# A change to a kernel

A Trainium2 kernel in raw Bass. Each change is traced through the code before it is run; then its result is given, and at the end why.

## The inputs

From the reference program:

~~~python
kernel_name = 'mk_gnn_resnorm_d4_gnn_r64_851eb8'
~~~

The reference program's inputs, by name, type and shape:

~~~text
x: float32 [100000, 128]
src: int32 [50000]
dst: int32 [50000]
edge_attr_20: float32 [50000, 20]
edge_weight: float32 [50000]
L0_gnn_W_self0: float32 [128, 128]
L0_gnn_b_self0: float32 [128]
L0_gnn_W_neigh0: float32 [128, 128]
L0_gnn_W_self1: float32 [128, 128]
L0_gnn_b_self1: float32 [128]
L0_gnn_W_neigh1: float32 [128, 128]
L2_gnn_W_in2f: float32 [128, 128]
L2_gnn_b_in2f: float32 [128]
L2_gnn_W_f1: float32 [128, 20]
L2_gnn_b_f1: float32 [128]
L2_gnn_W_f2: float32 [128, 128]
L2_gnn_b_f2: float32 [128]
L2_gnn_W_o1: float32 [128, 128]
L2_gnn_b_o1: float32 [128]
L2_gnn_W_o2: float32 [128, 128]
L2_gnn_b_o2: float32 [128]
L3_gnn_W: float32 [256, 128]
L3_gnn_b: float32 [128]
~~~

## The kernel

This version passes the check below. Parts that the changes do not touch are left out, as marked.

~~~python
from contextlib import ExitStack
import concourse.bass as bass
from concourse import mybir
P = 128
D = 128
N = 100000
E = 50000
G = 4
S = 7
LANES = P * G
C = S * -(-E // (LANES * S))
MAIN = C // S
TAIL_MAX = E // S + 1
FIELDS = 5
SRC, OUT, CONT, RDEG, DST = range(FIELDS)
PARTS = ((SRC, OUT + 1), (CONT, RDEG + 1), (DST, DST + 1))
E_PAD = LANES * C + C + S * (TAIL_MAX + 1)
NB = 4
BN = P * NB
BATCHES = -(-N // BN)
NP = BATCHES * BN
SN = 4
WITH = BATCHES // C
assert WITH * C == BATCHES
JG = 4
GE = P * JG
JH = JG // 2
HE = P * JH
SG = 4
GROUPS = SG * -(-E // (GE * SG))
RBF = 20
DUMMY = NP
AGG_ROWS = NP + GE + 1
EPS_LN = 1e-5
EPS = 1e-7
ONE_MINUS_SQ = float.fromhex("0x1.fffff8p-1")
F32 = mybir.dt.float32
I32 = mybir.dt.int32
ALU = mybir.AluOpType
ACT = mybir.ActivationFunctionType
AX = mybir.AxisListType.X
RED = bass.bass_isa.ReduceOp
CREDIT = 8
def done(t):
    return t + 1 + CREDIT
def freed(t, k):
    return t + 1 + CREDIT - k
def pipeline(blocks, slots, eng, stages, main=None):
    depth = max(stage[0] for stage in stages)
    every = [stage for stage in stages if len(stage) == 2]
    peel = max(1, -(-depth // slots))
    for s in range(peel * slots):
        for d, f, *_ in stages:
            if s >= d:
                f((s - d) // slots, (s - d) % slots)
    def loop(first, last, stages):
        with eng.Fori(first, last) as b:
            for u in range(slots):
                for d, f, *_ in stages:
                    back = (u - d) // slots
                    f(b + back if back else b, (u - d) % slots)
    if main is not None:
        loop(peel, main, stages)
    loop(peel if main is None else main, blocks, every)
    for s in range(depth):
        for d, f in every:
            if s < d:
                back = (s - d) // slots
                f(blocks + back if back else blocks, (s - d) % slots)
def held(eng, sem, value, hold):
    eng.wait_ge(sem, value)
    eng.sem_inc(hold, 1)
class Steps:
    def __init__(self, eng, sem):
        self.eng, self.sem, self.n = eng, sem, 0
    def do(self, ins):
        ins.then_inc(self.sem, 1)
        self.n += 1
    def settle(self):
        if self.n:
            self.eng.wait_ge(self.sem, self.n)
    def step(self, ins):
        self.do(ins)
        self.settle()
    def restart(self):
        if self.n:
            self.settle()
            self.eng.sem_clear(self.sem)
            self.n = 0
def lanes_of(v, n):
    return v.rearrange("p (g o) -> p g o", o=1).to_broadcast([P, n, D])
def over_rows(v, n):
    return v.rearrange("p (o d) -> p o d", o=1).to_broadcast([P, n, D])
def flat(t):
    return t[:].rearrange("p r d -> p (r d)")
def blocks_of(eng, tail):
    return eng.value_load(tail[0:1, 0:1], min_val=1, max_val=TAIL_MAX + 1) + MAIN
ZC = 2048
def clear_table(eng, table, zeros, cleared):
    line = table.rearrange("n d -> (n d)")
    total, at, count = table.shape[0] * table.shape[1], 0, 0
    while at < total:
        n = min(P * ZC, total - at)
        n -= n % P if n > P else 0
        eng.dma_start(line[at:at + n].rearrange("(p c) -> p c", p=P), zeros[:, 0:n // P]).then_inc(cleared, 16)
        at += n
        count += 1
    return count
def gnn_kernel(nc, a, out):
    x = a["x"]
    with ExitStack() as whole:
        def keep(name, shape, dt=F32):
            return whole.enter_context(nc.sbuf_tensor(name, shape, dt))
        meta = [nc.dram_tensor(f"meta{lo}", [S * (MAIN + TAIL_MAX + 1), P, (hi - lo) * G], I32, kind="Internal").ap()
                for lo, hi in PARTS]
        t_mean, t_part, t_z, x1, x2, x3 = (
            nc.dram_tensor(n, [NP, D], F32, kind="Internal").ap() for n in ("t_mean", "t_part", "t_z", "x1", "x2", "x3"))
        t_agg = nc.dram_tensor("t_agg", [AGG_ROWS, D], F32, kind="Internal").ap()
        zeros = keep("zeros", [P, ZC])
        ident = keep("ident", [P, P])
        consts = keep("consts", [P, 4])
        half, one = consts[:, 2:3], consts[:, 1:2]
        tail = keep("tail", [P, 1], I32)
        w = {n: keep("w_" + n, [P, D]) for n in ("g0", "g1", "g2", "c", "g", "in2f", "f2", "o1", "o2", "h3", "c3")}
        w_f1 = keep("w_f1", [RBF, D])
        col = keep("col", [P, 2])
        biases = keep("biases", [P, 4, D])
        prepare(nc, a, meta, zeros, t_mean, ident, consts, tail, w, w_f1, col, biases)
        mean_pass(nc, meta, tail, x, t_mean, zeros, (t_z, t_agg))
        second_mean_pass(nc, meta, tail, x, t_mean, t_part, t_z, ident, w)
        sage_nodes(nc, t_part, t_z, x1, x2)
        mobius_pass(nc, meta, tail, x1, x2, consts)
        schnet_edges(nc, a, x2, t_agg, ident, w, w_f1, col, biases, half, one)
        schnet_nodes(nc, x2, t_agg, x3, out, ident, w, col, biases[:, 2, :], half)
        last_pass(nc, meta, tail, x3, out, ident, w, biases[:, 3, :], consts)
def prepare(nc, a, meta, zeros, t_mean, ident, consts, tail, w, w_f1, col, biases):
    with ExitStack() as ctx:
        sems = []
        ctx.callback(nc.all_engine_barrier)
        ctx.callback(nc.clear_and_free_semaphores, sems)
        def sb(name, shape, dt=F32):
            return ctx.enter_context(nc.sbuf_tensor(name, shape, dt))
        def sem(name):
            sems.append(nc.alloc_semaphore("pre_" + name))
            return sems[-1]
        raw = {n: sb("raw_" + n, [P, D]) for n in ("s0", "n0", "s0t", "n0t", "s1t", "n1t")}
        bcol = sb("bcol", [P, 1])
        brow0 = sb("brow0", [P, D])
        brow1 = sb("brow1", [P, D])
        bwide = sb("bwide", [P, P])
        tmp = sb("tmp", [P, D])
        dwin = sb("dwin", [P, G, C + 2], I32)
        swin = sb("swin", [P, G, C], I32)
        W = sb("W", [P, G, C + 2])
        NS = sb("NS", [P, G, C + 1])
        SM = sb("SM", [P, G, C + 1])
        V, A, T1, RK, T2 = (sb(n, [P, G, C]) for n in ("V", "A", "T1", "RK", "T2"))
        msb = sb("msb", [P, C, FIELDS, G], I32)
        msf = msb[:].bitcast(F32)
        lanes = sb("lanes", [P, 2, G])
        lead = sb("lead", [P, 2])
        allr = sb("allr", [P, 2])
        tl = sb("tl", [P, 1], I32)
        dwt = sb("dwt", [P, G, S + 2], I32)
# ... lines 165 to 254 left out
        def _(dve):
# ... lines 256 to 259 left out
            def indices(W, NS, SM, V, A, T1, RK, T2, dwin, swin, mi, mf, n, a0, r0, in_tail):
# ... lines 261 to 273 left out
                c.settle()
# ... lines 275 to 279 left out
                c.settle()
                c.step(dve.tensor_scalar(T2[:], RK[:], 1.0, None, ALU.add))
                c.step(dve.reciprocal(m(mf, RDEG), s3(T2, 0, n)))
# ... lines 283 to 290 left out
            c.settle()
# ... lines 292 to 306 left out
            with dve.Fori(0, k_tail) as k:
# ... lines 308 to 310 left out
                c.settle()
# ... lines 312 to 327 left out
def load_meta(sp, mt, meta, b, u, scattered, meta_in, s_hold):
    if not (isinstance(b, int) and b == 0):
# ... lines 330 to 429 left out
        def step(b, u):
            return b * S + u
# ... lines 432 to 557 left out
def norm_factors_begin(dve, c, v, st, mv, arg):
    for j in range(NB):
        c.do(dve.bn_stats(out=st[:, j, :], in_=v[:, j, :]))
    c.settle()
    for j in range(NB):
        c.do(dve.bn_aggr(out=mv[:, j, :], in_=st[:, j, :]))
    c.settle()
    c.do(dve.tensor_scalar(arg[:, 0, :], mv[:, :, 1], EPS_LN, None, ALU.add))
    c.do(dve.tensor_scalar(arg[:, 1, :], mv[:, :, 1], 1.0 + EPS_LN / 4, EPS_LN * EPS_LN / 4, ALU.mult, ALU.add))
    c.settle()
    c.step(dve.reciprocal(arg[:, 2, :], arg[:, 0, :]))
# ... lines 569 to 572 left out
def sage_nodes(nc, t_part, t_z, x1, x2):
    with ExitStack() as ctx:
# ... lines 575 to 599 left out
        def _(act):
# ... lines 601 to 612 left out
            def norm(i, u):
# ... lines 614 to 625 left out
            pipeline(IT, SN, act, [(0, roots), (3, store), (1, norm)])
# ... lines 627 to 653 left out
def mobius_pass(nc, meta, tail, x1, x2, consts):
    with ExitStack() as ctx:
# ... lines 656 to 668 left out
        nrm = [sb(f"nrm{u}", [P, 4, G]) for u in range(S)]
        q = [sb(f"q{u}", [P, 22, G]) for u in range(S)]
        sc = sb("sc", [P, 10, G])
        lg = [sb(f"lg{u}", [P, 5, G]) for u in range(S)]
        st = [sb(f"st{u}", [P, G, 6]) for u in range(S)]
        mv = [sb(f"mv{u}", [P, G, 2]) for u in range(S)]
        rs = [sb(f"rs{u}", [P, 3, G]) for u in range(S)]
        eps_ln, one = consts[:, 0:1], consts[:, 1:2]
        meta_in, gathered, scattered = ([sem(f"{n}{u}") for u in range(S)] for n in ("meta_in", "gathered", "scattered"))
        s_sq, s_ab, s_part, s_msg, s_msq, s_run, s_rsq, s_log, s_arg, s_exp, s_cd, s_vc, s_vpart, s_st, s_rs, s_nb, s_row = (
            sem(k) for k in ("sq", "ab", "part", "msg", "msq", "run", "rsq", "log", "arg", "exp", "cd", "vc", "vpart", "st", "rs",
                             "nb", "row"))
        s_dve, s_act, s_hold = sem("dve"), sem("act"), sem("hold")
        block = ctx.enter_context(nc.Block())
        @block.sync
        def _(sp):
            n = blocks_of(sp, tail)
            pipeline(n, S, sp, [(0, lambda b, u: load_meta(sp, mt, meta, b, u, scattered, meta_in, s_hold))])
            for u in range(S):
                held(sp, scattered[u], n * (16 * G), s_hold)
        @block.gpsimd
        def _(pool):
            def gather(b, u):
                held(pool, meta_in[u], b * 48 + 48, s_hold)
                gather_rows(pool, x1, mt[u], SRC, xs[u], gathered[u])
                gather_rows(pool, x1, mt[u], DST, xd[u], gathered[u])
            def scatter(b, u):
                held(pool, s_row, done(b * S + u), s_hold)
                scatter_rows(pool, x2, mt[u], row[u], scattered[u])
            pipeline(blocks_of(pool, tail), S, pool, [(0, gather), (5, scatter)])
        @block.scalar
        def _(act):
            act.preload_act_table_set("natural_log_exp_and_others")
            c = Steps(act, s_act)
            for s in (s_sq, s_part, s_msq, s_rsq, s_log, s_exp, s_vpart, s_rs, s_row):
                act.sem_inc(s, CREDIT)
            def square(k, src, u):
                for g in range(G):
                    ins = act.activation(junk[:, k, g, :], src[u][:, g, :], ACT.Square, accum_out=nrm[u][:, k, g:g + 1])
                return ins
            def squares(b, u):
                t = b * S + u
                act.wait_ge(gathered[u], b * (32 * G) + 32 * G)
                act.wait_ge(s_nb, freed(t, S))
                act.wait_ge(s_sq, done(t - 1))
                square(0, xs, u)
                square(1, xd, u).then_inc(s_sq, 1)
            def message_part(b, u):
                act.wait_ge(s_ab, done(b * S + u))
                for g in range(G):
                    ins = act.activation(msg[u][:, g, :], xd[u][:, g, :], ACT.Copy, scale=q[u][:, 7, g:g + 1])
                ins.then_inc(s_part, 1)
            def message_square(b, u):
                act.wait_ge(s_msg, done(b * S + u))
                act.wait_ge(s_msq, done(b * S + u - 1))
                square(2, msg, u).then_inc(s_msq, 1)
            def run_square(b, u):
                act.wait_ge(s_run, done(b * S + u))
                act.wait_ge(s_rsq, done(b * S + u - 1))
                square(3, run, u).then_inc(s_rsq, 1)
            def logs(b, u):
                act.wait_ge(s_cd, done(b * S + u))
                c.step(act.activation(lg[u][:, 1, :], lg[u][:, 0, :], ACT.Ln))
                c.step(act.activation(lg[u][:, 2, :], lg[u][:, 1, :], ACT.Exp, scale=0.5))
                c.do(act.activation(lg[u][:, 4, :], lg[u][:, 0, :], ACT.Ln, bias=one, scale=-1.0))
                act.activation(lg[u][:, 3, :], lg[u][:, 2, :], ACT.Ln, bias=one).then_inc(s_log, 1)
                c.restart()
            def exps(b, u):
                act.wait_ge(s_arg, done(b * S + u))
                act.activation(q[u][:, 10, :], q[u][:, 9, :], ACT.Exp).then_inc(s_exp, 1)
            def value_part(b, u):
                act.wait_ge(s_vc, done(b * S + u))
                for g in range(G):
                    ins = act.activation(v[u][:, g, :], run[u][:, g, :], ACT.Copy, scale=q[u][:, 21, g:g + 1])
                ins.then_inc(s_vpart, 1)
            def rstd(b, u):
                act.wait_ge(s_st, done(b * S + u))
                c.step(act.activation(rs[u][:, 0, :], mv[u][:, :, 1], ACT.Ln, bias=eps_ln))
                act.activation(rs[u][:, 1, :], rs[u][:, 0, :], ACT.Exp, scale=-0.5).then_inc(s_rs, 1)
                c.restart()
            def norm(b, u):
                act.wait_ge(s_nb, done(b * S + u))
                act.wait_ge(meta_in[u], b * 48 + 48)
                for g in range(G):
# ... lines 753 to 760 stand in the diff
            c.do(dve.memset(run[S - 1][:], 0.0))
            c.step(dve.memset(nrm[S - 1][:, 3, :], 0.0))
            c.restart()
            for s in (s_ab, s_msg, s_run, s_cd, s_arg, s_st, s_vc, s_nb):
                dve.sem_inc(s, CREDIT)
            ts, tt, stt = dve.tensor_scalar, dve.tensor_tensor, dve.scalar_tensor_tensor
            def message_factors(b, u):
                dve.wait_ge(gathered[u], b * (32 * G) + 32 * G)
                dve.wait_ge(s_row, freed(b * S + u, S))
                k = q[u]
                for g in range(G):
                    c.do(dve.tensor_tensor_reduce(out=prod_m[:, g, :], in0=xs[u][:, g, :], in1=xd[u][:, g, :], scale=1.0,
                                                  scalar=0.0, op0=ALU.mult, op1=ALU.add, accum_out=k[:, 0, g:g + 1]))
                c.settle()
                c.do(ts(k[:, 1, :], k[:, 0, :], -2.0, 1.0, ALU.mult, ALU.add))
                dve.wait_ge(s_sq, done(b * S + u))
                c.step(tt(k[:, 2, :], nrm[u][:, 0, :], nrm[u][:, 1, :], ALU.mult))
                c.step(tt(k[:, 2, :], k[:, 2, :], k[:, 1, :], ALU.add))
                c.do(tt(k[:, 3, :], k[:, 1, :], nrm[u][:, 1, :], ALU.add))
                c.step(ts(k[:, 2, :], k[:, 2, :], EPS, None, ALU.max))
                c.step(dve.reciprocal(k[:, 5, :], k[:, 2, :]))
                c.do(tt(k[:, 6, :], k[:, 3, :], k[:, 5, :], ALU.mult))
                stt(k[:, 7, :], nrm[u][:, 0, :], -1.0, k[:, 5, :], ALU.add, ALU.mult).then_inc(s_ab, 1)
            def messages(b, u):
                c.settle()
                dve.wait_ge(s_part, done(b * S + u))
                for g in range(G):
                    ins = stt(msg[u][:, g, :], xs[u][:, g, :], q[u][:, 6, g:g + 1], msg[u][:, g, :], ALU.mult, ALU.add)
                ins.then_inc(s_msg, 1)
            def scan(b, u):
                t = b * S + u
# ... lines 792 to 803 stand in the diff
                c.do(stt(sc[:, 3, :], sc[:, 2, :], 1.0, m2, ALU.add, ALU.add))
                c.step(stt(sc[:, 5, :], sc[:, 2, :], 1.0, sc[:, 4, :], ALU.add, ALU.add))
                c.step(ts(sc[:, 5, :], sc[:, 5, :], EPS, None, ALU.max))
                c.do(tt(sc[:, 3, :], sc[:, 3, :], cont, ALU.mult))
                c.step(dve.reciprocal(sc[:, 7, :], sc[:, 5, :]))
                c.do(tt(sc[:, 9, :], sc[:, 6, :], sc[:, 7, :], ALU.mult))
                c.step(tt(sc[:, 8, :], sc[:, 3, :], sc[:, 7, :], ALU.mult))
                c.step(tt(prod_s[:], prev[:], lanes_of(sc[:, 8, :], G), ALU.mult))
                for g in range(G):
                    ins = stt(run[u][:, g, :], msg[u][:, g, :], sc[:, 9, g:g + 1], prod_s[:, g, :], ALU.mult, ALU.add)
                ins.then_inc(s_run, 1)
            def clip(b, u):
                dve.wait_ge(s_rsq, done(b * S + u))
                ts(lg[u][:, 0, :], nrm[u][:, 3, :], EPS * EPS, ONE_MINUS_SQ, ALU.max, ALU.min).then_inc(s_cd, 1)
            def arguments(b, u):
                dve.wait_ge(s_log, done(b * S + u))
                k = q[u]
                c.step(stt(k[:, 8, :], lg[u][:, 3, :], 2.0, lg[u][:, 4, :], ALU.mult, ALU.subtract))
# ... lines 822 to 846 stand in the diff
                tt(k[:, 21, :], k[:, 17, :], k[:, 19, :], ALU.mult).then_inc(s_vc, 1)
            def values(b, u):
                k = q[u]
                c.settle()
                c.step(ts(k[:, 20, :], k[:, 20, :], 1.0, None, ALU.add))
                dve.wait_ge(s_vpart, done(b * S + u))
                for g in range(G):
                    c.do(stt(v[u][:, g, :], xd[u][:, g, :], k[:, 20, g:g + 1], v[u][:, g, :], ALU.mult, ALU.add))
                c.settle()
                for g in range(G):
                    c.do(dve.bn_stats(out=st[u][:, g, :], in_=v[u][:, g, :]))
                c.settle()
                for g in range(G):
                    ins = dve.bn_aggr(out=mv[u][:, g, :], in_=st[u][:, g, :])
                ins.then_inc(s_st, 1)
            def bias(b, u):
                dve.wait_ge(s_rs, done(b * S + u))
                stt(rs[u][:, 2, :], mv[u][:, :, 0], -1.0, rs[u][:, 1, :], ALU.mult, ALU.mult).then_inc(s_nb, 1)
                c.restart()
            pipeline(blocks_of(dve, tail), S, dve,
                     [(4, arguments), (1, message_factors), (4, value_factors), (1, messages), (4, values), (3, clip),
                      (2, scan), (4, bias)])
def schnet_edges(nc, a, x2, t_agg, ident, w, w_f1, col, biases, half, one):
    with ExitStack() as ctx:
        sems = []
        ctx.callback(nc.all_engine_barrier)
        ctx.callback(nc.clear_and_free_semaphores, sems)
        def sb(n, shape, dt=F32):
            return ctx.enter_context(nc.sbuf_tensor("se_" + n, shape, dt))
        def sem(n):
            sems.append(nc.alloc_semaphore("se_" + n))
            return sems[-1]
        RG = range(SG)
        ic = [sb(f"ic{u}", [P, 2 * JG], I32) for u in RG]
        wc = [sb(f"wc{u}", [P, JG]) for u in RG]
        ft = [sb(f"ft{u}", [RBF, GE]) for u in RG]
        srow = [sb(f"srow{u}", [P, GE], I32) for u in RG]
        scol = [sb(f"scol{u}", [P, JG]) for u in RG]
        eq = [sb(f"eq{u}", [P, JG, HE]) for u in RG]
        cnt = [sb(f"cnt{u}", [P, JG]) for u in RG]
        idx = [sb(f"idx{u}", [P, JG], I32) for u in RG]
        xg = [sb(f"xg{u}", [P, JG, D]) for u in RG]
        xt = [sb(f"xt{u}", [P, GE]) for u in RG]
        ab = [sb(f"ab{u}", [P, GE]) for u in RG]
        sp_t = [sb(f"sp{u}", [P, GE]) for u in RG]
        bw = [sb(f"bw{u}", [P, JG, D]) for u in RG]
        hb = [sb(f"hb{u}", [P, JG, D]) for u in RG]
        wij = [sb(f"wij{u}", [P, JG, D]) for u in RG]
        msg = [sb(f"msg{u}", [P, JG, D]) for u in RG]
        tot = [sb(f"tot{u}", [P, JG, D]) for u in RG]
        earlier = sb("earlier", [P, JG, HE])
        dummy = sb("dummy", [P, JG])
        dummy_i = sb("dummy_i", [P, JG], I32)
        junk = sb("junk", [P, JG, HE])
        p_t, p_z, p_w, p_h = (ctx.enter_context(nc.psum_tensor(f"se_p{k}", [P, GE], F32)) for k in "tzwh")
        p_s = [ctx.enter_context(nc.psum_tensor(f"se_s{k}", [P, GE], F32)) for k in range(2)]
        cols_in = [sem(f"cols_in{u}") for u in RG]
        rest_in = [sem(f"rest_in{u}") for u in RG]
        gathered = [sem(f"gathered{u}") for u in RG]
        added = [sem(f"added{u}") for u in RG]
        s_tr, s_xt, s_h, s_z, s_ln, s_sp, s_w, s_wij, s_msg, s_eq, s_sum, s_tot, s_idx, s_abs, s_hb = (
            sem(k) for k in ("tr", "xt", "h", "z", "ln", "sp", "w", "wij", "msg", "eq", "sum", "tot", "idx", "abs", "hb"))
        s_dve, s_act, s_pool, s_hold, s_tri = sem("dve"), sem("act"), sem("pool"), sem("hold"), sem("tri")
        IT = GROUPS // SG
        block = ctx.enter_context(nc.Block())
        @block.sync
        def _(sp):
            def load(i, u):
                t = i * SG + u
                if not (isinstance(i, int) and i == 0):
                    held(sp, added[u], i * (16 * JG), s_hold)
                held(sp, s_z, freed(t, SG), s_hold)
                held(sp, s_wij, freed(t, SG), s_hold)
                held(sp, s_eq, freed(t, SG), s_hold)
                held(sp, s_msg, freed(t, SG), s_hold)
                sp.dma_start(ic[u][:], a["e_idx"][bass.ds(t * P, P)]).then_inc(cols_in[u], 16)
                sp.dma_start(wc[u][:], a["e_w"][bass.ds(t * P, P)]).then_inc(rest_in[u], 16)
                sp.dma_start(ft[u][:], a["attr_t"][:, bass.ds(t * GE, GE)]).then_inc(rest_in[u], 16)
                sp.dma_start(srow[u][:], a["src_row"][bass.ds(t, 1)].to_broadcast([P, GE])).then_inc(rest_in[u], 16)
            pipeline(IT, SG, sp, [(0, load)])
# ... lines 927 to 929 left out
        def _(pool):
            c = Steps(pool, s_pool)
            c.step(pool.memset(earlier[:], 1.0))
            for j in range(JG):
                ins = pool.affine_select(out=earlier[:, j, :], in_=earlier[:, j, :], compare_op=ALU.is_gt, fill=0.0,
# ... lines 935 to 944 left out
            def add(i, u, half):
# ... lines 946 to 952 left out
                elif not (isinstance(i, int) and i == 0):
# ... lines 954 to 1033 left out
        def _(dve):
# ... lines 1035 to 1066 left out
            def first(i, u):
# ... lines 1068 to 1073 left out
                c.settle()
# ... lines 1075 to 1088 left out
def schnet_nodes(nc, x2, t_agg, x3, out, ident, w, col, bias_o2, half):
    with ExitStack() as ctx:
# ... lines 1091 to 1158 left out
        def _(act):
# ... lines 1160 to 1183 left out
            def norm(i, u):
# ... lines 1185 to 1195 left out
            pipeline(IT, SN, act, [(2, softplus), (0, copy), (8, norm), (9, store), (6, roots)])
# ... lines 1197 to 1235 left out
def last_pass(nc, meta, tail, x3, out, ident, w, bias3, consts):
    with ExitStack() as ctx:
# ... lines 1238 to 1259 left out
        def step(b, u):
            return b * S + u
# ... lines 1262 to 1298 left out
        def _(act):
# ... lines 1300 to 1314 left out
            def rstd(b, u):
# ... lines 1316 to 1319 left out
            def norm(b, u):
# ... lines 1321 to 1325 left out
            pipeline(blocks_of(act, tail), S, act, [(1, copies), (0, scale), (2, norm), (1, rstd)])
        @block.vector
        def _(dve):
# ... lines 1329 to 1340 left out
            def values(b, u):
# ... lines 1342 to 1349 left out
                c.settle()
# ... lines 1351 to 1410 left out
~~~

## The check

Each version is built for the chip and then run in the instruction-level simulator with its race detector on. The run must end, and the outputs must be finite and agree with the reference within bounds. A version can fail by a data race, a semaphore race, a deadlock, NaN or inf, wrong values, a read of memory that it has not written, or a refusal by the build. The simulator fills memory that was never written with NaN and refuses most reads of bytes that still belong to an earlier tile.

## Change 1, to the kernel above

~~~diff
--- before.py
+++ after.py
@@ -753,8 +753,8 @@
                     ins = act.activation(row[u][:, g, :], v[u][:, g, :], ACT.Identity, bias=rs[u][:, 2, g:g + 1], scale=rs[u][:, 1, g:g + 1])
                 ins.then_inc(s_row, 1)
             pipeline(blocks_of(act, tail), S, act,
-                     [(0, squares), (4, exps), (1, message_part), (4, value_part), (1, message_square), (4, rstd),
-                      (2, run_square), (3, logs), (4, norm)])
+                     [(4, exps), (0, squares), (1, message_part), (4, value_part), (1, message_square), (4, rstd),
+                      (3, logs), (2, run_square), (4, norm)])
         @block.vector
         def _(dve):
             c = Steps(dve, s_dve)
@@ -792,12 +792,13 @@
                 dve.wait_ge(s_msq, done(t))
                 dve.wait_ge(s_run, done(t - 1))
                 prev, cont, m2 = run[u - 1], mf[u][:, CONT, :], nrm[u][:, 2, :]
+                if not (isinstance(b, int) and b == 0 and u == 0):
+                    dve.wait_ge(s_rsq, done(t - 1))
+                c.do(tt(sc[:, 1, :], nrm[u - 1][:, 3, :], cont, ALU.mult))
                 for g in range(G):
                     c.do(dve.tensor_tensor_reduce(out=prod_s[:, g, :], in0=prev[:, g, :], in1=msg[u][:, g, :], scale=1.0,
                                                   scalar=0.0, op0=ALU.mult, op1=ALU.add, accum_out=sc[:, 0, g:g + 1]))
-                if not (isinstance(b, int) and b == 0 and u == 0):
-                    dve.wait_ge(s_rsq, done(t - 1))
-                c.step(tt(sc[:, 1, :], nrm[u - 1][:, 3, :], cont, ALU.mult))
+                c.settle()
                 c.do(ts(sc[:, 6, :], sc[:, 1, :], -1.0, 1.0, ALU.mult, ALU.add))
                 c.do(tt(sc[:, 4, :], sc[:, 1, :], m2, ALU.mult))
                 c.step(stt(sc[:, 2, :], sc[:, 0, :], 2.0, cont, ALU.mult, ALU.mult))
@@ -822,25 +823,29 @@
                 tt(k[:, 9, :], k[:, 8, :], mf[u][:, RDEG, :], ALU.mult).then_inc(s_arg, 1)
             def value_factors(b, u):
                 k = q[u]
+                r2, x2n = nrm[u][:, 3, :], nrm[u][:, 1, :]
+                c.do(dve.reciprocal(k[:, 12, :], lg[u][:, 2, :]))
+                c.do(tt(k[:, 16, :], x2n, r2, ALU.mult))
+                c.do(ts(k[:, 17, :], x2n, -1.0, 1.0, ALU.mult, ALU.add))
                 for g in range(G):
                     c.do(dve.tensor_tensor_reduce(out=prod_v[:, g, :], in0=xd[u][:, g, :], in1=run[u][:, g, :], scale=1.0,
                                                   scalar=0.0, op0=ALU.mult, op1=ALU.add, accum_out=k[:, 11, g:g + 1]))
-                c.do(dve.reciprocal(k[:, 12, :], lg[u][:, 2, :]))
+                c.step(stt(k[:, 12, :], r2, EPS * EPS, k[:, 12, :], ALU.is_gt, ALU.mult))
                 dve.wait_ge(s_exp, done(b * S + u))
                 c.step(ts(k[:, 13, :], k[:, 10, :], 1.0, None, ALU.add))
+                c.do(stt(k[:, 14, :], k[:, 10, :], -1.0, k[:, 12, :], ALU.add, ALU.mult))
                 c.step(dve.reciprocal(k[:, 13, :], k[:, 13, :]))
-                c.step(stt(k[:, 13, :], k[:, 10, :], -1.0, k[:, 13, :], ALU.add, ALU.mult))
-                c.step(tt(k[:, 13, :], k[:, 13, :], k[:, 12, :], ALU.mult))
-                c.step(stt(k[:, 13, :], nrm[u][:, 3, :], EPS * EPS, k[:, 13, :], ALU.is_gt, ALU.mult))
+                c.step(tt(k[:, 13, :], k[:, 14, :], k[:, 13, :], ALU.mult))
                 c.do(tt(k[:, 14, :], k[:, 13, :], k[:, 13, :], ALU.mult))
-                c.step(tt(k[:, 15, :], k[:, 13, :], k[:, 11, :], ALU.mult))
-                c.do(tt(k[:, 14, :], k[:, 14, :], nrm[u][:, 3, :], ALU.mult))
-                c.do(ts(k[:, 17, :], nrm[u][:, 1, :], -1.0, 1.0, ALU.mult, ALU.add))
-                c.step(ts(k[:, 15, :], k[:, 15, :], 2.0, 1.0, ALU.mult, ALU.add))
-                c.do(tt(k[:, 16, :], nrm[u][:, 1, :], k[:, 14, :], ALU.mult))
-                c.do(tt(k[:, 18, :], k[:, 15, :], k[:, 14, :], ALU.add))
-                c.step(tt(k[:, 17, :], k[:, 17, :], k[:, 13, :], ALU.mult))
-                c.step(tt(k[:, 16, :], k[:, 16, :], k[:, 15, :], ALU.add))
+                c.do(stt(k[:, 15, :], k[:, 13, :], 2.0, k[:, 11, :], ALU.mult, ALU.mult))
+                c.settle()
+                c.do(tt(k[:, 16, :], k[:, 16, :], k[:, 14, :], ALU.mult))
+                c.do(tt(k[:, 18, :], r2, k[:, 14, :], ALU.mult))
+                c.settle()
+                c.do(stt(k[:, 16, :], k[:, 15, :], 1.0, k[:, 16, :], ALU.add, ALU.add))
+                c.do(tt(k[:, 17, :], k[:, 17, :], k[:, 13, :], ALU.mult))
+                c.do(stt(k[:, 18, :], k[:, 15, :], 1.0, k[:, 18, :], ALU.add, ALU.add))
+                c.settle()
                 c.step(ts(k[:, 16, :], k[:, 16, :], EPS, None, ALU.max))
                 c.step(dve.reciprocal(k[:, 19, :], k[:, 16, :]))
                 c.do(tt(k[:, 20, :], k[:, 18, :], k[:, 19, :], ALU.mult))
~~~

### Trace

1. Hunks in order.
   - Hunk 1, ACT stage list: `exps` goes ahead of `squares`, and `logs` ahead of `run_square`. It touches gathered[u], s_nb, s_sq, s_arg, s_exp, s_cd, s_log, s_run, s_rsq and the s_act counter.
   - Hunk 2, `scan`: the product into sc[:, 1] and its s_rsq wait go ahead of the four reduces, and a bare `c.settle()` replaces the step.
   - Hunk 3, `value_factors`: rows 12, 16 and 17 of q[u] are written first, the is_gt mask moves onto row 12, row 14 gets the numerator, and rows 15, 16 and 18 are fused. It touches q[u], nrm[u], lg[u], prod_v and s_dve.

2. Can the new ACT order deadlock? At step s ACT runs exps(s-4), squares(s), message_part(s-1), value_part(s-4), message_square(s-1), rstd(s-4), logs(s-3), run_square(s-2), norm(s-4). DVE runs arguments(s-4), message_factors(s-1), value_factors(s-4), messages(s-1), values(s-4), clip(s-3), scan(s-2), bias(s-4).
   - First full trip, s=4: exps(0) waits s_arg 9. arguments(0) waits s_log 9, which logs(0) gave at s=3.
   - message_factors(3) needs s_sq 12, from squares(3) at s=3. value_factors(0) needs s_exp 9, from the first ACT stage of s=4.
   - logs(1) needs s_cd from clip(1), which needs s_rsq from run_square(1) at s=3. scan(2) needs s_msq of 2 and s_rsq of 1, both given at s=3.
   
   Every one of these producers is earlier in the same step or in the previous step.

3. Middle trip, s=20: squares(20) waits s_nb freed(20, 7) = 22, the value after bias(13), which DVE ran at s=17. message_factors(19) waits s_row freed(19, 7) = 21, after norm(12) at s=16. In the epilogue s=0 begins with exps(blocks-1, 3), whose logs ran in the last loop step. No cycle appears.

4. Does moving `logs` disturb s_act? `rstd` ends in `c.restart()`, so n is 0 when `logs` starts. `logs` counts 1, 2, 3, settles at 3 and clears. Nothing between uses `c`. The clear follows the wait for every increment.

5. `scan`: is sc[:, 1] written while something still reads it? Its readers in the previous scan (rows 6, 4) are `do`s followed by steps that settled them. prev's norm nrm[u-1][:, 3] comes from run_square(t-1), and the s_rsq wait for done(t-1) stands before the read. At b=0, u=0 nrm[S-1] row 3 was memset and settled. The reduces write prod_s, last read by the previous run instructions, and `dve.wait_ge(s_run, done(t - 1))` covers those. Rows 0 and 1 are both settled before rows 6, 4 and 2 read them.

6. `value_factors`, sources of the early reads. lg[u][:, 2] is covered by the s_log wait in `arguments` of the same block. nrm row 3 is covered by s_rsq in `clip`, and row 1 by s_sq in `message_factors`. The old contents of rows 16 to 19 belonged to block t-7. Their last unsettled reader there was the row 21 product carrying s_vc, and `values(t-7)` waited s_vpart, which follows s_vc. These writes are ordered.

7. The opening instructions, in issue order:
   - `c.do(dve.reciprocal(k[:, 12, :], lg[u][:, 2, :]))`
   - `c.do(tt(k[:, 16, :], x2n, r2, ALU.mult))`
   - `c.do(ts(k[:, 17, :], x2n, -1.0, 1.0, ALU.mult, ALU.add))`
   - four `c.do` reduces into prod_v and row 11
   - `c.step(stt(k[:, 12, :], r2, EPS * EPS, k[:, 12, :], ALU.is_gt, ALU.mult))`

   Does a wait stand between the reciprocal and the read of row 12? `do` attaches an increment and adds to n without waiting. `step` is `self.do(ins)` followed by `self.settle()`, so its wait comes after the stt. With n0 as the count on entry, the reciprocal brings it to n0+1, rows 16 and 17 to n0+3, the reduces to n0+7 and the stt to n0+8. The first wait is for n0+8, behind the reader. `dve.wait_ge(s_exp, ...)` is later still.

8. Can an earlier wait order this pair? The waits of `arguments` and `message_factors` precede the reciprocal, so they cannot cover its completion. The removed text had the reciprocal as a `do`, then the step on row 13 with its settle, and row 12 was read only in a later product. That settle was the separation. The stt both reads and overwrites the P x G words of row 12, so the read-after-write and the write-after-write are both unwaited.

9. Do the six instructions between serve as order? The Trainium skill's VectorE page says the DRAIN does not make a same-engine read-after-write safe, and that a semaphore is needed in general. It also reports that one intervening DVE op removed the stale read in its measurement. On silicon the value could therefore come out right, but that is a timing observation with no semaphore edge. The kernel's own style waits for such a dependence even across other work: `values` begins with `c.settle()` before it rereads row 20, although `messages` stands between. A race check built on semaphore edges finds none here, in every block from the first.

10. The rest of the hunk. Row 14's numerator reads row 10 after s_exp and row 12 after the row 13 step. Row 13's reciprocal is a step. The product 14 x 13 is a step, then rows 14 and 15 are `do`s and settled. Rows 16 and 18 are settled, and the final forms of 16, 17 and 18 are settled again before the max. No other pair is open.

11. Arithmetic: row 13 is mask times (e-1)/(e+1)/r. Row 15 is 2·f·dot, row 16 becomes 1 + row 15 + x2·r2·f², and row 18 becomes 1 + row 15 + r2·f². These equal the former expressions. Row 12 is finite because the clip keeps the squared norm at EPS·EPS or above. The operands are SBUF fp32 tiles of the existing shapes.

12. Weighing: the ACT reorder and `scan` close. The one fault is the in-place mask on q[u][:, 12, :], issued with its producer unsettled. It is present on every schedule, and the values are likely right otherwise. The forecast is a data race report at the first `value_factors`. The remaining doubt is whether the detector accepts same-engine distance as order.

Verdict before the run: it fails with a data race (chance of passing: 7 in 100).

### Result

The version failed with a data race.

~~~text
RaceCondition: Single-core race (core 0)
READ(mob_q0) without proper synchronization with prior op WRITE(mob_q0) which is DVE instruction #4369, but this READ is only synchronized with DVE instructions through #4366.
Prior Instruction I-6940 : DVE Reciprocal out=[dt.float32@mob_q0_set+48:[[88, 128], [1, 4]]] in=[dt.float32@mob_lg0_set+8:[[20, 128], [1, 4]]]  update:S[mob_dve]++1
Current Instruction I-6947 : DVE TensorScalarPtr out=[dt.float32@mob_q0_set+48:[[88, 128], [1, 4]]] in=[dt.float32@mob_nrm0_set+12:[[16, 128], [1, 4]], 0.000000000000009999999999999998, dt.float32@mob_q0_set+48:[[88, 128], [1, 4]]] op0=AluOpType.is_gt reverse0=False op1=AluOpType.mult reverse1=False apply_transpose=False is_tensor_scalar_addr=False is_scalar_tensor_tensor=True is_tensor_tensor_scan=False negate_second_output=False  update:S[mob_dve]++1
~~~

## Trying a fix

Step 7 found this: I-6940 is the `reciprocal` into row 12 (`mob_q0_set+48` = 12 rows of 4), #4369; I-6947 is the masking `stt` reading it, synchronized only through #4366. The repair must wait for the reciprocal's increment first; a settle there keeps the fused mask.

~~~diff
--- before.py
+++ after.py
@@ -831,4 +831,5 @@
                     c.do(dve.tensor_tensor_reduce(out=prod_v[:, g, :], in0=xd[u][:, g, :], in1=run[u][:, g, :], scale=1.0,
                                                   scalar=0.0, op0=ALU.mult, op1=ALU.add, accum_out=k[:, 11, g:g + 1]))
+                c.settle()
                 c.step(stt(k[:, 12, :], r2, EPS * EPS, k[:, 12, :], ALU.is_gt, ALU.mult))
                 dve.wait_ge(s_exp, done(b * S + u))
~~~

The settle waits for n0+7, which counts the reciprocal at n0+1, so the mask's read and overwrite of row 12 are both ordered. It adds no increment, and every counted instruction is already issued, so it cannot deadlock. Rows 13 to 18 are settled before each reuse, and the new ACT order and `scan` close as well. The small doubt is a second race that the first report hid, or a wrong value. Chance of passing: 93 in 100.

The patched version passed the check.

The run confirms that ordering the reciprocal before the mask lets the whole change through; the patched version was not run on a chip. The patch cures the fault with more order than needed: n0+1 would do, and n0+7 also holds the mask behind rows 16 and 17 and the four reduces. A `c.settle()` ahead of the reduces would wait only for n0+3. The ACT order and `scan` were not tested alone.

## Why change 1 failed

The deciding rule comes from the message and the VectorE page: a same-engine read-after-write on VectorE needs a wait that covers the producer, or an explicit drain. In the first passing kernel, the row 13 step settled the reciprocal before row 12 was read.

On a chip, harm is unlikely: the skill page measured that one intervening DVE op removes the stale read, and six stand here. This exact pair was not run there.

The trace in hindsight. Steps 7 and 8 decided it, and both hold. The message settles step 12's doubt: the detector does not take same-engine distance as order.

The pass of the patched version shows no deadlock from the reordered ACT list and no value error from the fused factors in the simulator. No deciding step rested on left-out lines. The trace named no second fault, and the run showed none.

To carry over. When a change puts a read or an overwrite, in place or not, after a producer issued with `do`, check that some wait between the two covers the producer's increment, or that an explicit drain stands between them; on the `Steps` counter, the value waited for must reach the producer's count. The wait inside the reader's own `step` comes too late.
